# A change to a kernel

A Trainium2 kernel in raw Bass. Each change is traced through the code before it is run; then its result is given, and at the end why.

## The inputs

From the reference program:

~~~python
kernel_name = 'mk_adaln_d1_jaxref_r8_40eb1a'
~~~

The reference program's inputs, by name, type and shape:

~~~text
L0_attn_x: float32 [4, 1024, 128]
L0_attn_Wq: float32 [128, 1024]
L0_attn_bq: float32 [1024]
L0_attn_Wkv: float32 [128, 256]
L0_attn_bkv: float32 [256]
L0_attn_Wo: float32 [1024, 128]
L0_ffn_Wr: float32 [128, 32]
L0_ffn_br: float32 [32]
L0_ffn_Wg_s: float32 [128, 64]
L0_ffn_bg_s: float32 [64]
L0_ffn_Wu_s: float32 [128, 64]
L0_ffn_bu_s: float32 [64]
L0_ffn_Wd_s: float32 [64, 128]
L0_ffn_bd_s: float32 [128]
L0_ffn_Wg: float32 [32, 128, 64]
L0_ffn_bg: float32 [32, 64]
L0_ffn_Wu: float32 [32, 128, 64]
L0_ffn_bu: float32 [32, 64]
L0_ffn_Wd: float32 [32, 64, 128]
L0_ffn_bd: float32 [32, 128]
L0_c: float32 [4, 128]
L0_wmod: float32 [128, 768]
~~~

## The kernel

This version passes the check below. Parts that the changes do not touch are left out, as marked.

~~~python
import math
from contextlib import ExitStack
import numpy as np
import concourse.bass as bass
from concourse import mybir
F32 = mybir.dt.float32
F32R = mybir.dt.float32r
BF16 = mybir.dt.bfloat16
ALU = mybir.AluOpType
ACT = mybir.ActivationFunctionType
AX_X = mybir.AxisListType.X
P = 128
BATCH, TOKENS = 4, 1024
BLOCKS = TOKENS // P
HEADS = 8
HALF = 512
TILES = TOKENS // HALF
EXPERTS, INNER, TOP = 32, 64, 8
PAIRS = EXPERTS // 2
UNITS = PAIRS + 1
LN_EPS = 1e-5
MASKED = -1e30
SCALE = 1.0 / math.sqrt(P)
HI, LO = 0, 1
SHIFT_A, SCALE_A, GATE_A, SHIFT_F, SCALE_F, GATE_F = range(6)
PASSES = ((HI, HI), (LO, HI), (HI, LO))
ORDER = [3, 2, 1, 0, 7, 6, 5, 4]
PLACE = [ORDER.index(i) for i in range(BLOCKS)]
STEPS = [(0, j) for j in range(4)] + [(1, j) for j in range(8)]
NSTEP = len(STEPS)
PROB_AT = [P * i * (i + 1) // 2 for i in range(BLOCKS + 1)]
PE_A = [("project", 0), ("apply_prev", 10), ("apply_prev", 11), ("score", 7), ("turn", 0), ("score", 6), ("turn", 1),
        ("apply", 0), ("score", 5), ("turn", 2), ("apply", 1), ("score", 4), ("turn", 3), ("apply", 2)]
PE_B = [("score", 3), ("apply", 3), ("score", 2), ("turn", 4), ("turn", 5), ("project", 1), ("score", 1), ("turn", 6),
        ("apply", 4), ("score", 0), ("turn", 7), ("apply", 5), ("turn", 8), ("apply", 6), ("turn", 9),
        ("apply", 7), ("turn", 10), ("apply", 8), ("turn", 11), ("apply", 9)]
DVE_A = [("query", 0), ("out_prev", 1), ("max", 7), ("low", 0), ("max", 6), ("low", 1), ("inverse", 7), ("max", 5),
         ("inverse", 6), ("low", 2), ("max", 4), ("inverse", 5), ("low", 3), ("inverse", 4)]
DVE_B = [("max", 3), ("out", 0), ("max", 2), ("inverse", 3), ("low", 4), ("inverse", 2), ("max", 1),
         ("low", 5), ("query", 1), ("inverse", 1), ("max", 0), ("low", 6), ("inverse", 0)] + [
    ("low", s) for s in range(7, NSTEP)]
ACT_A = [("out_prev", 1), ("high", 0), ("exp", 7), ("high", 1), ("exp", 6), ("high", 2), ("exp", 5), ("high", 3),
         ("exp", 4)]
ACT_B = [("out", 0), ("exp", 3), ("high", 4), ("exp", 2), ("high", 5), ("exp", 1), ("high", 6), ("exp", 0)] + [
    ("high", s) for s in range(7, NSTEP)]
POOL_A = [("weights", 0), ("query", 0), ("norm", 7), ("norm", 6), ("norm", 5), ("norm", 4)]
POOL_B = [("norm", 3), ("norm", 2), ("query", 1), ("norm", 1), ("norm", 0)]
NEXT_HEAD = {("project", 0), ("project", 1), ("query", 0), ("query", 1), ("weights", 0)} | {
    (w, i) for w in ("score", "max", "exp", "inverse", "norm") for i in range(4)}
PE_TAIL = [("apply", 3), ("turn", 4), ("turn", 5), ("turn", 6), ("apply", 4), ("turn", 7), ("apply", 5),
           ("turn", 8), ("apply", 6), ("turn", 9), ("apply", 7), ("x", 0), ("turn", 10), ("apply", 8), ("x", 1),
           ("turn", 11), ("apply", 9), ("apply", 10), ("apply", 11), ("wo", 0), ("keys", 0), ("keys", 1),
           ("project", 0), ("values", 0), ("values", 1), ("project", 1), ("wo", 1), ("y", 0), ("score", 3),
           ("score", 2), ("wo", 2), ("score", 1), ("score", 0), ("y", 1)]
DVE_TAIL = [("stats", 0), ("out", 0), ("low", 4), ("low", 5), ("stats", 1), ("low", 6), ("aggregate", 0), ("low", 7),
            ("x", 0), ("low", 8), ("x", 1), ("low", 9), ("low", 10), ("low", 11), ("out", 1), ("k_sum", 0), ("k_sum", 1), ("query", 0),
            ("k_low", 0), ("k_low", 1), ("query", 1), ("v_low", 0), ("v_low", 1), ("y", 0), ("max", 3), ("max", 2),
            ("inverse", 3), ("inverse", 2), ("max", 1), ("max", 0), ("inverse", 1), ("inverse", 0), ("y", 1)]
ACT_TAIL = [("out", 0), ("high", 4), ("high", 5), ("high", 6), ("high", 7), ("high", 8), ("x", 0), ("high", 9),
            ("x", 1), ("high", 10), ("high", 11), ("out", 1), ("y", 0), ("k_high", 0), ("k_high", 1),
            ("v_high", 0), ("v_high", 1), ("exp", 3), ("exp", 2), ("y", 1), ("exp", 1), ("exp", 0)]
POOL_TAIL = [("rstd", 0), ("weights", 0), ("x", 0), ("x", 1), ("query", 0), ("query", 1), ("weights", 1), ("norm", 3), ("norm", 2),
             ("norm", 1), ("norm", 0)]
OLD_ROW = {"turn", "apply", "wo", "low", "high", "out"}
RING = 3
CHUNKS = [(0, 1), (1, 3), (3, 9), (9, UNITS)]
LAG = 2
def bass_adaln_attention_moe(nc, x_in, Wq, bq, Wkv, bkv, Wo, Wr, br, Wg_s, bg_s, Wu_s, bu_s, Wd_s, bd_s,
                             Wg, bg, Wu, bu, Wd, bd, c_in, wmod_in, eye_in, pe_in, mask_in, pick_in, out):
    with ExitStack() as ctx:
        def sb(name, shape, dt=F32):
            return ctx.enter_context(nc.sbuf_tensor(name, shape, dt))
        def psum(name, shape):
            return ctx.enter_context(nc.psum_tensor(name, shape, F32))
        def sem(name):
            return ctx.enter_context(nc.semaphore(name))
# ... lines 77 to 87 left out
        wo_hl = sb("wo_hl", [P, 2, HEADS, P], F32R)
# ... lines 89 to 107 left out
        yT = sb("yT", [P, 2, HALF])
# ... lines 109 to 132 left out
        oT_hl = arena[:, :].rearrange("p (a h t) -> p a h t", a=2, h=HEADS)
        w3_hl = arena[:, 0:6 * UNITS * P].rearrange("p (a m u n) -> p a m u n", a=2, m=3, u=UNITS)
        xn = yT[:, :, :].rearrange("p u (k e) -> p (u k) e", e=P)
        wo = qT[:, :].rearrange("p (h e) -> p h e", h=HEADS)
# ... lines 137 to 145 left out
        pick_raw = [wq[0:2 * EXPERTS, :, :], wo[0:2 * EXPERTS, :, :]]
        pick = qT_hl[0:2 * EXPERTS, :, :].rearrange("p a (u n) -> p (a u) n", n=P)
        turned = [psum("turned0", [P, HALF]), psum("turned1", [P, HALF])]
        mixed = psum("mixed", [P, HALF])
        project = psum("project", [P, HALF])
        scores = [psum("scores0", [P, 2 * HALF]), psum("scores1", [P, 2 * HALF])]
        y_ps = [mixed[:], scores[0][:, HALF:]]
        gate_ps = turned
        acc_ps = mixed
        misc_ps = project
        up_ps = [scores[0][:, 0:HALF], scores[0][:, HALF:]]
        weight_ps = [scores[1][:, 0:HALF], scores[1][:, HALF:]]
        mod_in = sem("mod_in")
# ... lines 159 to 186 left out
        q_sum = sem("q_sum")
# ... lines 188 to 198 left out
        o_high = sem("o_high")
        o_split = sem("o_split")
        y_mm = sem("y_mm")
        y_done = sem("y_done")
# ... lines 203 to 210 left out
        rstd2_done = sem("rstd2_done")
        xn2_done = sem("xn2_done")
# ... lines 213 to 236 left out
        CREDIT = 2
        def f32(ap):
            return ap.bitcast(F32)
        def row(b):
            return bass.ds(b, 1)
        def wait_apart(engine, loaded, count, *waits):
            known = [(signal, value if isinstance(value, int) else engine.to_reg(value)) for signal, value in waits]
            engine.wait_ge(loaded, count)
            for signal, value in known:
                engine.wait_ge(signal, value)
        def split3(pe, to, left, right, first=True, last=True):
            for n, (a, c) in enumerate(PASSES):
                mm = pe.matmul(to, left[a], right[c], start=first and n == 0, stop=last and n == 2)
            return mm
        def hl(ap, *at):
            return [ap[(slice(None), part) + at] for part in (HI, LO)]
        def is_first(t):
            return isinstance(t, int) and t == 0
# ... lines 255 to 294 left out
        ATTN_IN = 16 * 8
        FFN_IN = 16 * 15
        @block.gpsimd
        def _(pool):
# ... lines 299 to 310 left out
            def weights(n, h):
                pool.tensor_copy(wq_hl[:, HI, :], wq[:, row(h), :].rearrange("p a d -> p (a d)")).then_inc(wq_high, 1)
                wait_apart(pool, attn_in, ATTN_IN, (wq_high, n + 1))
                pool.tensor_tensor(wq_hl[:, LO, :], wq[:, row(h), :].rearrange("p a d -> p (a d)"),
                                   f32(wq_hl[:, HI, :]), ALU.subtract).then_inc(wq_split, 1)
            def query(n, u):
                at = slice(u * HALF, (u + 1) * HALF)
                wait_apart(pool, attn_in, ATTN_IN, (q_sum, CREDIT + 2 * n + u + 1))
                pool.tensor_scalar(qT_hl[:, HI, at], qT[:, at], 1.0, 1.0, ALU.mult, ALU.mult).then_inc(q_high, 1)
                pool.wait_ge(q_high, 2 * n + u + 1)
                pool.tensor_tensor(qT_hl[:, LO, at], qT[:, at], f32(qT_hl[:, HI, at]), ALU.subtract).then_inc(q_split, 1)
            def norm(n, i):
                wait_apart(pool, attn_in, ATTN_IN, (inverted, BLOCKS * n + PLACE[i] + 1))
                at = slice(PROB_AT[i], PROB_AT[i + 1])
                pool.tensor_scalar(probs[:, at], probs[:, at], rtotal[:, i:i + 1], 1.0, ALU.mult, ALU.mult)\
                    .then_inc(normed, 1)
            def segment(todo, n, h, more):
                for what, i in todo:
                    if (what, i) in NEXT_HEAD:
                        if more:
                            {"weights": lambda n, i: weights(n, h + 1), "norm": norm, "query": query}[what](n + 1, i)
                    else:
                        norm(n, i)
            def rstd_of(b):
                wait_apart(pool, attn_in, ATTN_IN, (ln_step, b * 3 + 3))
                pool.tensor_tensor(rstd[:], var_eps[:], minus_half[:], ALU.pow).then_inc(rstd_done, 1)
            def split_x(b, u):
                at = slice(u * HALF, (u + 1) * HALF)
                wait_apart(pool, attn_in, ATTN_IN, (hT_done, b * 2 + u + 1))
                pool.tensor_scalar(hT_hl[:, HI, at], hT[:, at], 1.0, 1.0, ALU.mult, ALU.mult).then_inc(hT_high, 1)
                pool.wait_ge(hT_high, b * 2 + u + 1)
                pool.tensor_tensor(hT_hl[:, LO, at], hT[:, at], f32(hT_hl[:, HI, at]), ALU.subtract)\
                    .then_inc(hT_split, 1)
            def prepare(b):
                for what, i in POOL_TAIL:
                    if what == "rstd":
                        rstd_of(b)
                    elif what == "x":
                        split_x(b, i)
                    elif what == "weights":
                        weights(b * HEADS + i, i)
                    else:
                        {"norm": norm, "query": query}[what](b * HEADS, i)
            def heads(b):
                first = b * HEADS
                segment(POOL_A[1:], first, 0, True)
                with pool.Fori(0, HEADS - 2) as h:
                    segment(POOL_B, first + h, h, True)
                    segment(POOL_A, first + (h + 1), h + 1, True)
                segment(POOL_B, first + (HEADS - 2), HEADS - 2, True)
                segment(POOL_A, first + (HEADS - 1), HEADS - 1, False)
# ... lines 362 to 370 left out
            def rstd2(t):
                wait_apart(pool, ffn_in, FFN_IN, (ln2_step, t * 3 + 3))
                pool.tensor_tensor(rstd[:, 0:4], var_eps[:, 0:4], minus_half[:, 0:4], ALU.pow).then_inc(rstd2_done, 1)
            def split_x2(t, r):
                wait_apart(pool, ffn_in, FFN_IN, (x2_done, t + 1))
                pool.tensor_scalar(x2T_hl[:, HI, r, :], x2T[:, r, :], 1.0, 1.0, ALU.mult, ALU.mult).then_inc(x2_high, 1)
                pool.wait_ge(x2_high, t + 1)
                pool.tensor_tensor(x2T_hl[:, LO, r, :], x2T[:, r, :], f32(x2T_hl[:, HI, r, :]), ALU.subtract)\
                    .then_inc(x2_split, 1)
            def split_hidden(g, r):
                wait_apart(pool, ffn_in, FFN_IN, (down_mm, CREDIT + g - 1), (hidden, g + 1))
                pool.tensor_scalar(act_hl[:, HI, r, :], hf[:, r, :], 1.0, 1.0, ALU.mult, ALU.mult).then_inc(act_high, 1)
                pool.wait_ge(act_high, g + 1)
                pool.tensor_tensor(act_hl[:, LO, r, :], hf[:, r, :], f32(act_hl[:, HI, r, :]), ALU.subtract)\
                    .then_inc(act_split, 1)
            def tile_body(b, u, more):
                t = b * TILES + u
                for p in range(UNITS):
                    split_hidden(t * UNITS + p, (u + p) % 2)
                    if more and p == 4:
                        rstd2(t + 1)
                    if more and p == 7:
                        split_x2(t + 1, (u + 1) % 2)
            rstd2(0)
            split_x2(0, 0)
            with pool.Fori(0, BATCH - 1) as b:
                tile_body(b, 0, True)
                tile_body(b, 1, True)
# ... lines 399 to 401 left out
        def _(dve):
# ... lines 403 to 416 left out
            dve.tensor_copy(mod[:].rearrange("p b j -> p j b"),
                            project[:, 0:6 * BATCH].rearrange("p (j b) -> p j b", j=6)).then_inc(dve_setup, 1)
            dve.wait_ge(dve_setup, 4)
            gates = list(enumerate((GATE_A, GATE_F)))
            for k, j in gates:
                last = dve.tensor_scalar(sign[:, k, :], mod[:, :, j], 0.0, 2.0, ALU.is_ge, ALU.mult)
            last.then_inc(dve_setup, 1)
            dve.wait_ge(dve_setup, 5)
            for k, j in gates:
                last = dve.scalar_tensor_tensor(floor[:, k, :], sign[:, k, :], -1.0, mod[:, :, j], ALU.add, ALU.mult)
            last.then_inc(dve_setup, 1)
            dve.wait_ge(dve_setup, 6)
            dve.tensor_scalar(floor[:], floor[:], 0.25, None, ALU.max).then_inc(dve_setup, 1)
# ... lines 430 to 432 left out
            for j in (SCALE_A, SCALE_F):
                last = dve.tensor_scalar(mod[:, :, j], mod[:, :, j], 1.0, None, ALU.add)
            last.then_inc(dve_setup, 1)
            dve.wait_ge(dve_setup, 8)
            def query(n, u):
                at = slice(u * HALF, (u + 1) * HALF)
                dve.wait_ge(q_split, CREDIT + 2 * n + u - 1)
                dve.wait_ge(q_mm, 2 * n + u + 1)
                return at
            def query_of(n, h, u):
                at = query(n, u)
                dve.scalar_tensor_tensor(qT[:, at], project[:], bqT[:, row(h)], peT[:, at], ALU.add, ALU.add)\
                    .then_inc(q_sum, 1)
            def maximum(n, i):
                k = PLACE[i]
                dve.wait_ge(score_mm, BLOCKS * n + k + 1)
                dve.tensor_reduce(nmax[:, i:i + 1], scores[k % 2][:, 0:P * (i + 1)], AX_X, ALU.max, negate=True)\
                    .then_inc(max_done, 1)
            def inverse(n, i):
                dve.wait_ge(exp_done, BLOCKS * n + PLACE[i] + 1)
                dve.reciprocal(rtotal[:, i:i + 1], total[:, i:i + 1]).then_inc(inverted, 1)
            def low(n, s):
                u, j = STEPS[s]
                at = slice(P * max(j - 4 * u, 0), HALF)
                dve.wait_ge(p_high, NSTEP * n + s + 1)
                dve.tensor_tensor(pT_hl[:, LO, s % RING, at], turned[s % 2][:, at], f32(pT_hl[:, HI, s % RING, at]),
                                  ALU.subtract).then_inc(p_split, 1)
            def out_low(n, h, u):
                at = slice(u * HALF, (u + 1) * HALF)
                dve.wait_ge(o_high, 2 * n + u + 1)
                dve.scalar_tensor_tensor(oT_hl[:, LO, row(h), at].rearrange("p a t -> p (a t)"), mixed[:], bkvT[:, 1:2],
                                         f32(oT_hl[:, HI, row(h), at].rearrange("p a t -> p (a t)")),
                                         ALU.add, ALU.subtract).then_inc(o_split, 1)
# ... lines 466 to 482 left out
            def statistics(b, u):
                if u == 0:
                    dve.tensor_copy(ln_mod[:], mod[:, row(b), SHIFT_A:SCALE_A + 1].rearrange("p a j -> p (a j)"))
                for k in range(4 * u, 4 * u + 4):
                    last = dve.bn_stats(stats[:, k, :], x[:, row(b * BLOCKS + k), :].rearrange("p a e -> p (a e)"))
                if u == 1:
                    last.then_inc(ln_step, 1)
            def aggregate(b):
                wait_apart(dve, x_first, 16, (ln_step, b * 3 + 1))
                for k in range(BLOCKS):
                    last = dve.bn_aggr(mv[:, k, :], stats[:, k, :])
                last.then_inc(ln_step, 1)
                dve.wait_ge(ln_step, b * 3 + 2)
                dve.tensor_scalar(var_eps[:], mv[:, :, 1], LN_EPS, None, ALU.add).then_inc(ln_step, 1)
            def normalise(b, u):
                if u == 0:
                    dve.wait_ge(rstd_done, b + 1)
                for k in range(4 * u, 4 * u + 4):
                    last = dve.tensor_scalar(xn[:, k, :], x[:, row(b * BLOCKS + k), :].rearrange("p a e -> p (a e)"),
                                             mv[:, k, 0:1], rstd[:, k:k + 1], ALU.subtract, ALU.mult)
                last.then_inc(xn_done, 1)
            def key_sum(b, u):
                at = slice(u * HALF, (u + 1) * HALF)
                dve.wait_ge(k_mm, b * 2 + u + 1)
                dve.scalar_tensor_tensor(kT[:, at], scores[0][:, at], bkvT[:, 0:1], peT[:, at], ALU.add, ALU.add)\
                    .then_inc(k_sum, 1)
            def key_low(b, u):
                at = slice(u * HALF, (u + 1) * HALF)
                dve.wait_ge(k_high, b * 2 + u + 1)
                dve.scalar_tensor_tensor(kT_hl[:, LO, at], kT[:, at], SCALE, f32(kT_hl[:, HI, at]),
                                         ALU.mult, ALU.subtract).then_inc(k_split, 1)
            def value_low(b, u):
                at = slice(u * HALF, (u + 1) * HALF)
                dve.wait_ge(v_high, b * 2 + u + 1)
                dve.tensor_tensor(v_hl[:, LO, at], turned[u][:], f32(v_hl[:, HI, at]), ALU.subtract)\
                    .then_inc(v_split, 1)
            def add_attention(b, u):
                dve.wait_ge(y_turned, b * 2 + u + 1)
                rows = x[:, bass.ds(b * BLOCKS + 4 * u, 4), :]
                dve.tensor_tensor(rows, y_ps[u].rearrange("p (k e) -> p k e", k=4), rows, ALU.add)\
                    .then_inc(x1_done, 1)
            def turn_row(b, old, new):
                n = (b + 1) * HEADS - 1
                if old:
                    dve.tensor_copy(cur[:, GATE_A:GATE_A + 1], mod[:, row(b), GATE_A:GATE_A + 1].rearrange("p a j -> p (a j)"))
                for what, i in DVE_TAIL:
                    if not (old if what in OLD_ROW or what == "y" else new):
                        continue
                    if what == "stats":
                        statistics(b + 1, i)
                    elif what == "aggregate":
                        aggregate(b + 1)
                    elif what == "query":
                        query_of(n + 1, 0, i)
                    elif what == "out":
                        out_low(n, HEADS - 1, i)
                    elif what in ("max", "inverse"):
                        {"max": maximum, "inverse": inverse}[what](n + 1, i)
                    elif what == "low":
                        low(n, i)
                    elif what == "y":
                        add_attention(b, i)
                    else:
                        {"x": normalise, "k_sum": key_sum, "k_low": key_low, "v_low": value_low}[what](b + 1, i)
            def heads(b):
                first = b * HEADS
                segment(DVE_A, first, 0, True, False)
                with dve.Fori(0, HEADS - 2) as h:
                    segment(DVE_B, first + h, h, True, True)
                    segment(DVE_A, first + (h + 1), h + 1, True, True)
                segment(DVE_B, first + (HEADS - 2), HEADS - 2, True, True)
                segment(DVE_A, first + (HEADS - 1), HEADS - 1, False, True)
# ... lines 555 to 562 left out
            def stats2(t, b):
                dve.wait_ge(x1_done, CREDIT + 2 * BATCH)
                dve.tensor_copy(ln_mod[:], mod[:, row(b), SHIFT_F:SCALE_F + 1].rearrange("p a j -> p (a j)"))
                for k in range(4):
                    last = dve.bn_stats(stats[:, k, :], x[:, row(t * 4 + k), :].rearrange("p a e -> p (a e)"))
                last.then_inc(ln2_step, 1)
                wait_apart(dve, ffn_in, FFN_IN, (ln2_step, t * 3 + 1))
                for k in range(4):
                    last = dve.bn_aggr(mv[:, k, :], stats[:, k, :])
                last.then_inc(ln2_step, 1)
                dve.wait_ge(ln2_step, t * 3 + 2)
                dve.tensor_scalar(var_eps[:, 0:4], mv[:, 0:4, 1], LN_EPS, None, ALU.add).then_inc(ln2_step, 1)
            def normalise2(t):
                dve.wait_ge(rstd2_done, t + 1)
                for k in range(4):
                    last = dve.tensor_scalar(xn[:, k, :], x[:, row(t * 4 + k), :].rearrange("p a e -> p (a e)"),
                                             mv[:, k, 0:1], rstd[:, k:k + 1], ALU.subtract, ALU.mult)
                last.then_inc(xn2_done, 1)
            def add_br(t):
                dve.wait_ge(logit_mm, t + 1)
                for k in range(4):
                    last = dve.tensor_tensor(lg[:, k, :], misc_ps[:, k * EXPERTS:(k + 1) * EXPERTS], br_rows[:], ALU.add)
                last.then_inc(logit_done, 1)
            def route(t):
                wait_apart(dve, ffn_in, FFN_IN, (aff_done, t + 1))
                for k in range(4):
                    last = dve.max(top[:, k, :], aff[:, k, :])
                last.then_inc(route_step, 1)
                wait_apart(dve, ffn_in, FFN_IN, (route_step, t * 4 + 1))
                for k in range(4):
                    dve.match_replace(rest[:, k, :], top[:, k, :], aff[:, k, :], 0.0)
                dve.tensor_reduce(top_sum[:], top[:], AX_X, ALU.add).then_inc(route_step, 1)
                dve.wait_ge(route_step, t * 4 + 2)
                dve.tensor_tensor(chosen[:], aff[:], rest[:], ALU.subtract)
                dve.tensor_scalar(top_eps[:], top_sum[:], 1e-9, None, ALU.add).then_inc(route_step, 1)
                dve.wait_ge(route_step, t * 4 + 3)
                dve.reciprocal(top_inv[:], top_eps[:]).then_inc(route_step, 1)
                dve.wait_ge(route_step, t * 4 + 4)
                for k in range(4):
                    for c in range(2):
                        last = dve.tensor_scalar(weight2[:, k, c * EXPERTS:(c + 1) * EXPERTS], chosen[:, k, :],
                                                 top_inv[:, k:k + 1], None, ALU.mult)
                last.then_inc(weight_done, 1)
            def split_weight(t, r):
                dve.wait_ge(weight_turned, t + 1)
                dve.tensor_copy(weightT[:, r, :], misc_ps[0:2 * EXPERTS, :]).then_inc(weight_high, 1)
                dve.wait_ge(weight_high, t + 1)
                dve.tensor_tensor(weightT[EXPERTS:, r, :], misc_ps[EXPERTS:2 * EXPERTS, :],
                                  f32(weightT[EXPERTS:, r, :]), ALU.subtract).then_inc(weight_split, 1)
            def hidden_of(t, p, r):
                g = t * UNITS + p
                dve.wait_ge(silu_done, g + 1)
                dve.wait_ge(up_mm, g + 1)
                if p == PAIRS:
                    dve.wait_ge(act_split, CREDIT + g - 1)
                    dve.scalar_tensor_tensor(hf[:, r, :], up_ps[r], b2[:, 1, p:p + 1], gs[:, r, :], ALU.add, ALU.mult)\
                        .then_inc(hidden, 1)
                    return
                dve.scalar_tensor_tensor(prod[:, r, :], up_ps[r], b2[:, 1, p:p + 1], gs[:, r, :], ALU.add, ALU.mult)\
                    .then_inc(prod_done, 1)
                dve.wait_ge(act_split, CREDIT + g - 1)
                dve.wait_ge(prod_done, t * PAIRS + p + 1)
                dve.tensor_tensor(hf[:, r, :], prod[:, r, :], weight_ps[r], ALU.mult).then_inc(hidden, 1)
            def gate_of(b):
                dve.wait_ge(y2_done, b * TILES + 1)
                dve.tensor_copy(cur[:, GATE_F:], mod[:, row(b), GATE_F:].rearrange("p a j -> p (a j)"))
                dve.tensor_tensor(gate_bds[:], mod[:, row(b), GATE_F:].rearrange("p a j -> p (a j)"), bds[:], ALU.mult)\
                    .then_inc(gate_cur, 1)
            def add_out(t):
                dve.wait_ge(y2_turned, t + 1)
                rows = x[:, bass.ds(t * 4, 4), :]
                dve.tensor_tensor(rows, misc_ps[:].rearrange("p (k e) -> p k e", k=4), rows, ALU.add)\
                    .then_inc(out_done, 1)
            def tile_body(b, u, more):
                t = b * TILES + u
                r1 = (u + 1) % 2
                for p in range(LAG + 1, UNITS):
                    hidden_of(t, p, (u + p) % 2)
                    if p == 3 and u == 0:
                        gate_of(b)
                    if more:
                        if p == 3:
                            stats2(t + 1, b + u)
                        if p == 5:
                            normalise2(t + 1)
                        if p == 9:
                            add_br(t + 1)
                        if p == 11:
                            route(t + 1)
                        if p == 13:
                            split_weight(t + 1, r1)
                if more:
                    for p in range(LAG + 1):
                        hidden_of(t + 1, p, (r1 + p) % 2)
                add_out(t)
            dve.wait_ge(ffn_in, FFN_IN)
            dve.memset(f32(bd_l[:]), 0.0)
            dve.tensor_copy(bd_h[:], bd2[:]).then_inc(bd_high, 1)
            dve.wait_ge(bd_high, 1)
            dve.tensor_tensor(bd_l[0:EXPERTS, :], bd2[0:EXPERTS, :], f32(bd_h[0:EXPERTS, :]), ALU.subtract)\
                .then_inc(bd_split, 1)
            stats2(0, 0)
            normalise2(0)
            n = 0
            for a, c in CHUNKS:
                for m in range(3):
                    n += 1
                    dve.wait_ge(w_high, n)
                    dve.tensor_tensor(w3_hl[:, LO, m, a:c, :], w3[:, m, a:c, :], f32(w3_hl[:, HI, m, a:c, :]),
                                      ALU.subtract).then_inc(w_split, 1)
                if a == 0:
                    add_br(0)
                    route(0)
                    split_weight(0, 0)
            for p in range(LAG + 1):
                hidden_of(0, p, p % 2)
            with dve.Fori(0, BATCH - 1) as b:
                tile_body(b, 0, True)
                tile_body(b, 1, True)
# ... lines 682 to 684 left out
        def _(act):
# ... lines 686 to 688 left out
            def exponent(n, i):
                k = PLACE[i]
                act.wait_ge(max_done, BLOCKS * n + k + 1)
                act.activation(probs[:, PROB_AT[i]:PROB_AT[i + 1]], scores[k % 2][:, 0:P * (i + 1)], ACT.Exp,
                               bias=nmax[:, i:i + 1], accum_out=total[:, i:i + 1]).then_inc(exp_done, 1)
            def high(n, s):
                u, j = STEPS[s]
                at = slice(P * max(j - 4 * u, 0), HALF)
                act.wait_ge(applied, NSTEP * n + s + 1)
                act.wait_ge(p_turned, NSTEP * n + s + 1)
                act.activation(pT_hl[:, HI, s % RING, at], turned[s % 2][:, at], ACT.Copy).then_inc(p_high, 1)
            def out_high(n, h, u):
                at = slice(u * HALF, (u + 1) * HALF)
                wait_apart(act, attn_in, ATTN_IN, (applied, RING + NSTEP * n + (4, 12)[u]))
                act.activation(oT_hl[:, HI, row(h), at].rearrange("p a t -> p (a t)"), mixed[:], ACT.Identity,
                               bias=bkvT[:, 1:2]).then_inc(o_high, 1)
            def segment(todo, n, h, more, prev):
                for what, i in todo:
                    if what == "exp":
# ... lines 708 to 717 left out
            def modulate(b, u):
                at = slice(u * HALF, (u + 1) * HALF)
                act.wait_ge(x_turned, b * 2 + u + 1)
                act.activation(hT[:, at], scores[0][:, at], ACT.Identity, bias=ln_mod[:, 0:1],
                               scale=ln_mod[:, 1:2]).then_inc(hT_done, 1)
            def key_high(b, u):
                at = slice(u * HALF, (u + 1) * HALF)
                act.wait_ge(k_sum, b * 2 + u + 1)
                act.activation(kT_hl[:, HI, at], kT[:, at], ACT.Copy, scale=SCALE).then_inc(k_high, 1)
            def value_high(b, u):
                at = slice(u * HALF, (u + 1) * HALF)
                act.wait_ge(v_mm, b * 2 + u + 1)
                act.activation(v_hl[:, HI, at], turned[u][:], ACT.Copy).then_inc(v_high, 1)
            def gated(b, u):
                act.wait_ge(y_mm, b * 2 + u + 1)
                act.activation(yT[:, u, :], scores[1][:, u * HALF:(u + 1) * HALF], ACT.Identity,
                               scale=cur[:, GATE_A:GATE_A + 1]).then_inc(y_done, 1)
            def turn_row(b, old, new):
                n = (b + 1) * HEADS - 1
                for what, i in ACT_TAIL:
                    if not (old if what in OLD_ROW or what == "y" else new):
                        continue
                    if what == "exp":
                        exponent(n + 1, i)
                    elif what == "out":
                        out_high(n, HEADS - 1, i)
                    elif what == "high":
                        high(n, i)
                    elif what == "y":
                        gated(b, i)
                    else:
                        {"x": modulate, "k_high": key_high, "v_high": value_high}[what](b + 1, i)
            def heads(b):
                first = b * HEADS
                segment(ACT_A, first, 0, True, False)
                with act.Fori(0, HEADS - 2) as h:
                    segment(ACT_B, first + h, h, True, True)
                    segment(ACT_A, first + (h + 1), h + 1, True, True)
                segment(ACT_B, first + (HEADS - 2), HEADS - 2, True, True)
                segment(ACT_A, first + (HEADS - 1), HEADS - 1, False, True)
# ... lines 758 to 765 left out
            def modulate2(t, r):
                act.wait_ge(x2_turned, t + 1)
                act.activation(x2T[:, r, :], misc_ps[:], ACT.Identity, bias=ln_mod[:, 0:1], scale=ln_mod[:, 1:2])\
                    .then_inc(x2_done, 1)
            def affinity(t):
                act.wait_ge(logit_done, t + 1)
                act.activation(aff[:], lg[:], ACT.Sigmoid).then_inc(aff_done, 1)
            def silu(t, p, r):
                g = t * UNITS + p
                if p >= 2 or not is_first(t):
                    act.wait_ge(hidden, g - 1)
                act.wait_ge(gate_mm, g + 1)
                act.activation(gs[:, r, :], gate_ps[r][:], ACT.Silu, bias=b2[:, 0, p:p + 1]).then_inc(silu_done, 1)
            def gated_out(t, b):
                act.wait_ge(gate_cur, b + 1)
                act.wait_ge(down_mm, CREDIT + (t + 1) * UNITS)
                act.activation(yT[:, 1, :], acc_ps[:], ACT.Identity, bias=gate_bds[:], scale=cur[:, GATE_F:])\
                    .then_inc(y2_done, 1)
            def tile_body(b, u, more):
                t = b * TILES + u
                r1 = (u + 1) % 2
                for p in range(LAG + 1, UNITS):
                    silu(t, p, (u + p) % 2)
                    if more and p == 6:
                        modulate2(t + 1, r1)
                    if more and p == 10:
                        affinity(t + 1)
                if more:
                    for p in range(2):
                        silu(t + 1, p, (r1 + p) % 2)
                gated_out(t, b)
                if more:
# ... lines 798 to 812 left out
        def _(pe):
# ... lines 814 to 817 left out
            for j in range(6):
                mm = pe.matmul(project[:, j * BATCH:(j + 1) * BATCH], wmod[:, j * P:(j + 1) * P], cT[:, 3, :],
                               start=True, stop=True)
            mm.then_inc(mod_mm, 1)
            pe.wait_ge(attn_in, ATTN_IN)
            pe.wait_ge(pool_setup, 5)
            def project_q(n, u):
                at = slice(u * HALF, (u + 1) * HALF)
                pe.wait_ge(wq_split, n + 1)
                pe.wait_ge(q_sum, CREDIT + 2 * n + u)
                split3(pe, project[:], hl(wq_hl), hl(hT_hl, at)).then_inc(q_mm, 1)
            def score(n, i, wait=True):
                k, u = PLACE[i], i // 4
                pe.wait_ge(q_split, CREDIT + 2 * n + u + 1)
                if wait:
                    pe.wait_ge(exp_done, BLOCKS * n + k - 1)
                width = P * (i + 1)
                diagonal = slice(P * i, width)
                for c in range(0, width, HALF):
                    at = slice(c, min(c + HALF, width))
                    q, kk = hl(qT_hl, slice(P * i, P * (i + 1))), hl(kT_hl, at)
                    pe.matmul(scores[k % 2][:, at], q[HI], kk[HI], start=True, stop=False)
                    if at.stop == width:
                        pe.matmul(scores[k % 2][:, diagonal], eye_b[:], mask_b[:], start=False, stop=False)
                    pe.matmul(scores[k % 2][:, at], q[HI], kk[LO], start=False, stop=False)
                    mm = pe.matmul(scores[k % 2][:, at], q[LO], kk[HI], start=False, stop=True)
                mm.then_inc(score_mm, 1)
            def turn(n, s):
                u, j = STEPS[s]
                pe.wait_ge(normed, BLOCKS * n + 4 * (u + 1))
                pe.wait_ge(p_split, CREDIT + NSTEP * n + s - 1)
                for i in range(max(j, 4 * u), 4 * (u + 1)):
                    mm = pe.transpose(turned[s % 2][:, P * (i - 4 * u):P * (i - 4 * u + 1)],
                                      probs[:, PROB_AT[i] + P * j:PROB_AT[i] + P * (j + 1)], eye[:])
                mm.then_inc(p_turned, 1)
            def apply(n, s):
                u, j = STEPS[s]
                at = slice(P * max(j - 4 * u, 0), HALF)
                pe.wait_ge(p_split, CREDIT + NSTEP * n + s + 1)
                if j == 0:
                    pe.wait_ge(o_split, CREDIT + 2 * n + u)
                values = hl(v_hl, slice(P * j, P * (j + 1)))
                split3(pe, mixed[:, at], values, [pT_hl[:, a, s % RING, at] for a in (HI, LO)],
                       first=(j == 0), last=(j == 4 * u + 3)).then_inc(applied, 1)
            def segment(todo, n, more, prev):
                for what, i in todo:
                    if what == "apply_prev":
                        if prev:
                            apply(n - 1, i)
                        continue
                    m = n + 1 if (what, i) in NEXT_HEAD else n
                    if (what, i) in NEXT_HEAD and not more:
                        continue
                    {"score": score, "turn": turn, "apply": apply, "project": project_q}[what](m, i)
            def turn_x(b, u):
                pe.wait_ge(xn_done, b * 2 + u + 1)
                for k in range(4 * u, 4 * u + 4):
                    mm = pe.transpose(scores[0][:, P * k:P * (k + 1)], xn[:, k, :], eye[:])
                mm.then_inc(x_turned, 1)
            def keys(b, u):
                at = slice(u * HALF, (u + 1) * HALF)
                pe.wait_ge(hT_split, b * 2 + u + 1)
                split3(pe, scores[0][:, at], hl(wkv_hl, slice(0, P)), hl(hT_hl, at)).then_inc(k_mm, 1)
            def values(b, u):
                for k in range(4 * u, 4 * u + 4):
                    mm = split3(pe, turned[u][:, P * (k - 4 * u):P * (k - 4 * u + 1)],
                                hl(hT_hl, slice(P * k, P * (k + 1))), hl(wkv_hl, slice(P, 2 * P)))
                mm.then_inc(v_mm, 1)
            def project_out(b, part):
                u = min(part, 1)
                if part < 2:
                    pe.wait_ge(o_split, CREDIT + b * 2 * HEADS + 2 * HEADS - 1 + u)
                at = slice(u * HALF, (u + 1) * HALF)
                for h in (range(HEADS), range(HEADS // 2), range(HEADS // 2, HEADS))[part]:
                    mm = split3(pe, scores[1][:, at], hl(wo_hl, h), hl(oT_hl, h, at),
                                first=(h == 0), last=(h == HEADS - 1))
                if part != 1:
                    mm.then_inc(y_mm, 1)
            def turn_y(b, u):
                pe.wait_ge(y_done, b * 2 + u + 1)
                for k in range(4):
                    mm = pe.transpose(y_ps[u][:, P * k:P * (k + 1)], yT[:, u, P * k:P * (k + 1)], eye[:])
                mm.then_inc(y_turned, 1)
            def turn_row(b, old, new):
                n = (b + 1) * HEADS - 1
                for what, i in PE_TAIL:
                    if not (old if what in OLD_ROW or what == "y" else new):
                        continue
                    if what in ("turn", "apply"):
                        {"turn": turn, "apply": apply}[what](n, i)
                    elif what in ("wo", "y"):
                        {"wo": project_out, "y": turn_y}[what](b, i)
                    elif what == "project":
                        project_q(n + 1, i)
                    elif what == "score":
                        if i == 3:
                            pe.wait_ge(k_split, b * 2 + 4)
                        if i == 2 and old:
                            pe.wait_ge(y_done, b * 2 + 1)
                        score(n + 1, i, wait=PLACE[i] >= 2)
                    else:
                        {"x": turn_x, "keys": keys, "values": values}[what](b + 1, i)
            def heads(b):
                first = b * HEADS
                pe.wait_ge(v_split, 2 * b + 2)
                segment(PE_A[:1], first, True, False)
                pe.wait_ge(x1_done, CREDIT + 2 * b)
                segment(PE_A[1:], first, True, False)
                with pe.Fori(0, HEADS - 2) as h:
                    segment(PE_B, first + h, True, True)
                    segment(PE_A, first + (h + 1), True, True)
                segment(PE_B, first + (HEADS - 2), True, True)
                segment(PE_A, first + (HEADS - 1), False, True)
# ... lines 931 to 936 left out
            def turn_x2(t):
                pe.wait_ge(xn2_done, t + 1)
                for k in range(4):
                    mm = pe.transpose(misc_ps[:, P * k:P * (k + 1)], xn[:, k, :], eye[:])
                mm.then_inc(x2_turned, 1)
            def logits(t, r):
                pe.wait_ge(x2_done, t + 1)
                for k in range(4):
                    mm = pe.matmul(misc_ps[:, EXPERTS * k:EXPERTS * (k + 1)], x2T[:, r, P * k:P * (k + 1)], wr[:],
                                   start=True, stop=True)
                mm.then_inc(logit_mm, 1)
            def turn_weights(t):
                wait_apart(pe, pool_setup, 5, (weight_done, t + 1))
                for k in range(4):
                    mm = pe.transpose(misc_ps[0:2 * EXPERTS, P * k:P * (k + 1)], weight2[:, k, :], eye[:])
                mm.then_inc(weight_turned, 1)
            def up_gate(t, g, p, q, r):
                if p == 0:
                    pe.wait_ge(x2_split, t + 1)
                    pe.wait_ge(weight_split, t + 1)
                pe.wait_ge(silu_done, g - 1) if p >= 2 or not is_first(t) else None
                right = [x2T_hl[:, a, q, :] for a in (HI, LO)]
                split3(pe, gate_ps[r][:], hl(w3_hl, 0, p), right).then_inc(gate_mm, 1)
                if p >= 2 or not is_first(t):
                    pe.wait_ge(hidden, g - 1)
                if p < PAIRS:
                    pe.matmul(weight_ps[r], pick[:, p, :], weightT[:, q, :], start=True, stop=True)
                split3(pe, up_ps[r], hl(w3_hl, 1, p), right).then_inc(up_mm, 1)
            def down(t, g, p, q, r):
                if p == 0:
                    pe.wait_ge(y2_done, t + 1)
                    pe.matmul(acc_ps[:], bd_h[:], weightT[:, q, :], start=True, stop=False)
                    pe.matmul(acc_ps[:], bd_l[:], weightT[:, q, :], start=False, stop=False)
                pe.wait_ge(act_split, CREDIT + g + 1)
                mm = split3(pe, acc_ps[:], hl(w3_hl, 2, p), [act_hl[:, a, r, :] for a in (HI, LO)],
                            first=False, last=(p == PAIRS)).then_inc(down_mm, 1)
                return mm
            def turn_out(t):
                pe.wait_ge(y2_done, t + 2)
                for k in range(4):
                    mm = pe.transpose(misc_ps[:, P * k:P * (k + 1)], yT[:, 1, P * k:P * (k + 1)], eye[:])
                mm.then_inc(y2_turned, 1)
            def tile_body(b, u, more):
                t = b * TILES + u
                q, q1 = u % 2, (u + 1) % 2
                for p in range(LAG + 1, UNITS):
                    up_gate(t, t * UNITS + p, p, q, (u + p) % 2)
                    down(t, t * UNITS + p - LAG, p - LAG, q, (u + p) % 2)
                    if more:
                        if p == 6:
                            turn_x2(t + 1)
                        if p == 8:
                            logits(t + 1, q1)
                        if p == 12:
                            turn_weights(t + 1)
                for p in range(LAG):
                    if more:
                        up_gate(t + 1, (t + 1) * UNITS + p, p, q1, (q1 + p) % 2)
                    down(t, t * UNITS + UNITS - LAG + p, UNITS - LAG + p, q, (u + UNITS - LAG + p) % 2)
                if more:
# ... lines 997 to 1017 left out
_INS = ['L0_attn_x', 'L0_attn_Wq', 'L0_attn_bq', 'L0_attn_Wkv', 'L0_attn_bkv', 'L0_attn_Wo', 'L0_ffn_Wr',
        'L0_ffn_br', 'L0_ffn_Wg_s', 'L0_ffn_bg_s', 'L0_ffn_Wu_s', 'L0_ffn_bu_s', 'L0_ffn_Wd_s', 'L0_ffn_bd_s',
        'L0_ffn_Wg', 'L0_ffn_bg', 'L0_ffn_Wu', 'L0_ffn_bu', 'L0_ffn_Wd', 'L0_ffn_bd', 'L0_c', 'L0_wmod']
_OUTS = [((BATCH, TOKENS, P), 'float32')]
# ... lines 1022 to 1049 left out
def kernel(**inputs):
# ... lines 1051 to 1056 left out
    for name, a in [(name, laid_out(name, _np.asarray(inputs[name]))) for name in _INS] + list(constants().items()):
        a = _np.ascontiguousarray(a)
        arrays[f"in_{name}_dram"] = a
        args.append(nc.dram_tensor(f"in_{name}_dram", a.shape, _mybir.dt.from_np(a.dtype), kind="ExternalInput").ap())
    for i, (shape, dtype) in enumerate(_OUTS):
        dt = _mybir.dt.from_np(_np.dtype(dtype))
        args.append(nc.dram_tensor(f"out_{i}_dram", shape, dt, kind="ExternalOutput").ap())
# ... lines 1064 to 1068 left out
~~~

## The check

Each version is built for the chip and then run in the instruction-level simulator with its race detector on. The run must end, and the outputs must be finite and agree with the reference within bounds. A version can fail by a data race, a semaphore race, a deadlock, NaN or inf, wrong values, a read of memory that it has not written, or a refusal by the build. The simulator fills memory that was never written with NaN and refuses most reads of bytes that still belong to an earlier tile. The race detector takes semaphore waits and drains, with what follows from them, as order. Queue order serves between TensorE's matmuls and transposes, except in the row-tile case below; on another engine it does not order a compute instruction's write after an earlier compute instruction's read, whatever the distance. It also counts as data races, when nothing orders them, two engines on one PSUM bank and 32-partition quadrant, reads included; two matmuls from different row tiles of one tiling mode into one bank and quadrant; and two Pool instructions in which different Q7 cores both read or both write the same 16 partitions, the cores being counted from each operand's start partition. A wait on an engine's compute instruction covers its earlier compute instructions. Most reads of SBUF or PSUM bytes last written under another tensor's name are refused, padding included.

## Change 1, to the kernel above

~~~diff
--- before.py
+++ after.py
@@ -47,11 +47,11 @@
 POOL_B = [("norm", 3), ("norm", 2), ("query", 1), ("norm", 1), ("norm", 0)]
 NEXT_HEAD = {("project", 0), ("project", 1), ("query", 0), ("query", 1), ("weights", 0)} | {
     (w, i) for w in ("score", "max", "exp", "inverse", "norm") for i in range(4)}
-PE_TAIL = [("apply", 3), ("turn", 4), ("turn", 5), ("turn", 6), ("apply", 4), ("turn", 7), ("apply", 5),
+PE_TAIL = [("apply", 3), ("wo", 0), ("turn", 4), ("turn", 5), ("wo", 1), ("turn", 6), ("apply", 4), ("turn", 7), ("apply", 5),
            ("turn", 8), ("apply", 6), ("turn", 9), ("apply", 7), ("x", 0), ("turn", 10), ("apply", 8), ("x", 1),
-           ("turn", 11), ("apply", 9), ("apply", 10), ("apply", 11), ("wo", 0), ("keys", 0), ("keys", 1),
-           ("project", 0), ("values", 0), ("values", 1), ("project", 1), ("wo", 1), ("y", 0), ("score", 3),
-           ("score", 2), ("wo", 2), ("score", 1), ("score", 0), ("y", 1)]
+           ("turn", 11), ("apply", 9), ("apply", 10), ("apply", 11), ("wo", 2), ("wo", 3), ("keys", 0),
+           ("keys", 1), ("project", 0), ("values", 0), ("values", 1), ("project", 1), ("wo", 4), ("wo", 5), ("y", 0),
+           ("score", 3), ("score", 2), ("wo", 6), ("wo", 7), ("score", 1), ("score", 0), ("y", 1)]
 DVE_TAIL = [("stats", 0), ("out", 0), ("low", 4), ("low", 5), ("stats", 1), ("low", 6), ("aggregate", 0), ("low", 7),
             ("x", 0), ("low", 8), ("x", 1), ("low", 9), ("low", 10), ("low", 11), ("out", 1), ("k_sum", 0), ("k_sum", 1), ("query", 0),
             ("k_low", 0), ("k_low", 1), ("query", 1), ("v_low", 0), ("v_low", 1), ("y", 0), ("max", 3), ("max", 2),
@@ -149,6 +149,7 @@
         mixed = psum("mixed", [P, HALF])
         project = psum("project", [P, HALF])
         scores = [psum("scores0", [P, 2 * HALF]), psum("scores1", [P, 2 * HALF])]
+        wo_ps = [project[:], scores[1][:, HALF:]]
         y_ps = [mixed[:], scores[0][:, HALF:]]
         gate_ps = turned
         acc_ps = mixed
@@ -387,9 +388,9 @@
                 t = b * TILES + u
                 for p in range(UNITS):
                     split_hidden(t * UNITS + p, (u + p) % 2)
-                    if more and p == 4:
+                    if more and p == 5:
                         rstd2(t + 1)
-                    if more and p == 7:
+                    if more and p == 9:
                         split_x2(t + 1, (u + 1) % 2)
             rstd2(0)
             split_x2(0, 0)
@@ -566,28 +567,32 @@
                 for k in range(4):
                     last = dve.bn_stats(stats[:, k, :], x[:, row(t * 4 + k), :].rearrange("p a e -> p (a e)"))
                 last.then_inc(ln2_step, 1)
+            def aggregate2(t):
                 wait_apart(dve, ffn_in, FFN_IN, (ln2_step, t * 3 + 1))
                 for k in range(4):
                     last = dve.bn_aggr(mv[:, k, :], stats[:, k, :])
                 last.then_inc(ln2_step, 1)
                 dve.wait_ge(ln2_step, t * 3 + 2)
                 dve.tensor_scalar(var_eps[:, 0:4], mv[:, 0:4, 1], LN_EPS, None, ALU.add).then_inc(ln2_step, 1)
-            def normalise2(t):
-                dve.wait_ge(rstd2_done, t + 1)
-                for k in range(4):
+            def normalise2(t, ks):
+                if 0 in ks:
+                    dve.wait_ge(rstd2_done, t + 1)
+                for k in ks:
                     last = dve.tensor_scalar(xn[:, k, :], x[:, row(t * 4 + k), :].rearrange("p a e -> p (a e)"),
                                              mv[:, k, 0:1], rstd[:, k:k + 1], ALU.subtract, ALU.mult)
-                last.then_inc(xn2_done, 1)
+                if 3 in ks:
+                    last.then_inc(xn2_done, 1)
             def add_br(t):
                 dve.wait_ge(logit_mm, t + 1)
                 for k in range(4):
                     last = dve.tensor_tensor(lg[:, k, :], misc_ps[:, k * EXPERTS:(k + 1) * EXPERTS], br_rows[:], ALU.add)
                 last.then_inc(logit_done, 1)
-            def route(t):
+            def top_eight(t):
                 wait_apart(dve, ffn_in, FFN_IN, (aff_done, t + 1))
                 for k in range(4):
                     last = dve.max(top[:, k, :], aff[:, k, :])
                 last.then_inc(route_step, 1)
+            def choose(t):
                 wait_apart(dve, ffn_in, FFN_IN, (route_step, t * 4 + 1))
                 for k in range(4):
                     dve.match_replace(rest[:, k, :], top[:, k, :], aff[:, k, :], 0.0)
@@ -597,6 +602,7 @@
                 dve.tensor_scalar(top_eps[:], top_sum[:], 1e-9, None, ALU.add).then_inc(route_step, 1)
                 dve.wait_ge(route_step, t * 4 + 3)
                 dve.reciprocal(top_inv[:], top_eps[:]).then_inc(route_step, 1)
+            def weigh(t):
                 dve.wait_ge(route_step, t * 4 + 4)
                 for k in range(4):
                     for c in range(2):
@@ -643,13 +649,21 @@
                     if more:
                         if p == 3:
                             stats2(t + 1, b + u)
-                        if p == 5:
-                            normalise2(t + 1)
-                        if p == 9:
+                        if p == 4:
+                            aggregate2(t + 1)
+                        if p == 6:
+                            normalise2(t + 1, (0, 1))
+                        if p == 7:
+                            normalise2(t + 1, (2, 3))
+                        if p == 10:
                             add_br(t + 1)
-                        if p == 11:
-                            route(t + 1)
+                        if p == 12:
+                            top_eight(t + 1)
                         if p == 13:
+                            choose(t + 1)
+                        if p == 14:
+                            weigh(t + 1)
+                        if p == 16:
                             split_weight(t + 1, r1)
                 if more:
                     for p in range(LAG + 1):
@@ -662,7 +676,8 @@
             dve.tensor_tensor(bd_l[0:EXPERTS, :], bd2[0:EXPERTS, :], f32(bd_h[0:EXPERTS, :]), ALU.subtract)\
                 .then_inc(bd_split, 1)
             stats2(0, 0)
-            normalise2(0)
+            aggregate2(0)
+            normalise2(0, range(4))
             n = 0
             for a, c in CHUNKS:
                 for m in range(3):
@@ -672,7 +687,9 @@
                                       ALU.subtract).then_inc(w_split, 1)
                 if a == 0:
                     add_br(0)
-                    route(0)
+                    top_eight(0)
+                    choose(0)
+                    weigh(0)
                     split_weight(0, 0)
             for p in range(LAG + 1):
                 hidden_of(0, p, p % 2)
@@ -730,7 +747,7 @@
                 act.activation(v_hl[:, HI, at], turned[u][:], ACT.Copy).then_inc(v_high, 1)
             def gated(b, u):
                 act.wait_ge(y_mm, b * 2 + u + 1)
-                act.activation(yT[:, u, :], scores[1][:, u * HALF:(u + 1) * HALF], ACT.Identity,
+                act.activation(yT[:, u, :], wo_ps[u], ACT.Identity,
                                scale=cur[:, GATE_A:GATE_A + 1]).then_inc(y_done, 1)
             def turn_row(b, old, new):
                 n = (b + 1) * HEADS - 1
@@ -786,9 +803,9 @@
                 r1 = (u + 1) % 2
                 for p in range(LAG + 1, UNITS):
                     silu(t, p, (u + p) % 2)
-                    if more and p == 6:
+                    if more and p == 8:
                         modulate2(t + 1, r1)
-                    if more and p == 10:
+                    if more and p == 12:
                         affinity(t + 1)
                 if more:
                     for p in range(2):
@@ -884,14 +901,17 @@
                                 hl(hT_hl, slice(P * k, P * (k + 1))), hl(wkv_hl, slice(P, 2 * P)))
                 mm.then_inc(v_mm, 1)
             def project_out(b, part):
-                u = min(part, 1)
-                if part < 2:
-                    pe.wait_ge(o_split, CREDIT + b * 2 * HEADS + 2 * HEADS - 1 + u)
-                at = slice(u * HALF, (u + 1) * HALF)
-                for h in (range(HEADS), range(HEADS // 2), range(HEADS // 2, HEADS))[part]:
-                    mm = split3(pe, scores[1][:, at], hl(wo_hl, h), hl(oT_hl, h, at),
-                                first=(h == 0), last=(h == HEADS - 1))
-                if part != 1:
+                u, h = part // 4, part % 4 * 2
+                at = slice(u * HALF, (u + 1) * HALF)
+                if part == 0:
+                    pe.wait_ge(q_sum, CREDIT + b * 2 * HEADS + 2 * HEADS)
+                if part == 3:
+                    pe.wait_ge(o_split, CREDIT + b * 2 * HEADS + 2 * HEADS - 1)
+                if part == 4:
+                    pe.wait_ge(o_split, CREDIT + b * 2 * HEADS + 2 * HEADS)
+                for k in (h, h + 1):
+                    mm = split3(pe, wo_ps[u], hl(wo_hl, k), hl(oT_hl, k, at), first=(k == 0), last=(k == HEADS - 1))
+                if h + 2 == HEADS:
                     mm.then_inc(y_mm, 1)
             def turn_y(b, u):
                 pe.wait_ge(y_done, b * 2 + u + 1)
@@ -908,12 +928,12 @@
                     elif what in ("wo", "y"):
                         {"wo": project_out, "y": turn_y}[what](b, i)
                     elif what == "project":
+                        if i == 0 and old:
+                            pe.wait_ge(y_done, b * 2 + 1)
                         project_q(n + 1, i)
                     elif what == "score":
                         if i == 3:
                             pe.wait_ge(k_split, b * 2 + 4)
-                        if i == 2 and old:
-                            pe.wait_ge(y_done, b * 2 + 1)
                         score(n + 1, i, wait=PLACE[i] >= 2)
                     else:
                         {"x": turn_x, "keys": keys, "values": values}[what](b + 1, i)
@@ -983,11 +1003,11 @@
                     up_gate(t, t * UNITS + p, p, q, (u + p) % 2)
                     down(t, t * UNITS + p - LAG, p - LAG, q, (u + p) % 2)
                     if more:
-                        if p == 6:
+                        if p == 8:
                             turn_x2(t + 1)
-                        if p == 8:
+                        if p == 10:
                             logits(t + 1, q1)
-                        if p == 12:
+                        if p == 15:
                             turn_weights(t + 1)
                 for p in range(LAG):
                     if more:
~~~

### Trace

1. Hunks in order.
- `PE_TAIL`: "wo" goes from 3 parts to 8. Parts 0 and 1 move up beside the turns, 2 and 3 stand before keys, 4 and 5 after project 1, 6 and 7 after score 2.
- `wo_ps`: half 0 goes to bank `project`, half 1 stays in the upper bank of `scores[1]`.
- Pool `tile_body`: rstd2 p 4→5, split_x2 7→9.
- DVE: `stats2` gives up `aggregate2`; `normalise2` takes `ks`; `route` becomes `top_eight`, `choose`, `weigh`. Semaphores ln2_step, rstd2_done, xn2_done, route_step.
- DVE `tile_body`: new places 3, 4, 6, 7, 10, 12, 13, 14, 16. The prologue calls all pieces.
- ACT `gated` reads `wo_ps[u]`; modulate2 6→8, affinity 10→12.
- PE `project_out`: new waits on q_sum and o_split; y_mm per half.
- PE `turn_row`: the y_done wait moves from score 2 to project 0.
- PE `tile_body`: turn_x2 8, logits 10, turn_weights 15.

2. Part arithmetic. `u, h = part // 4, part % 4 * 2`: parts 0..3 give u=0 and h=0,2,4,6; parts 4..7 give u=1 with the same h. `first=(k == 0)` holds in parts 0 and 4, `last` in 3 and 7. `if h + 2 == HEADS` increments y_mm in parts 3 and 7, two per batch, which matches `act.wait_ge(y_mm, b * 2 + u + 1)`.

3. Can part 0 overwrite `project` while DVE still reads the last query sum? For b=0 the last head is n=7. Its `query_of` calls raise q_sum to CREDIT+16. Part 0 waits for `CREDIT + b * 2 * HEADS + 2 * HEADS` = CREDIT+16. For b=3 this is CREDIT+64, and head 31 gives 2·32. The bank is free exactly then. The next head's project comes later on PE, so the wait needs nothing from the future.

4. Does anything clear the half-built sum in `project`? By the Trainium skill's PSUM page, a `first_mm` clears has_written bits over the whole bank and the written quadrants. Between parts 0 and 3 PE issues turns (`turned`), applies (`mixed`) and x (`scores[0]`). None touches `project`. For half 1, parts 4..7 sit in `scores[1]` columns 512..1023. Between them, y 0 writes `mixed`, score 3 has PLACE 0 and writes `scores[0]` 0..511, and score 2 has PLACE 1 and writes `scores[1]` 0..383, the lower bank. Both groups survive.

5. Are the oT_hl operands written before parts 0 to 2, which have no o_split wait? `apply(n, 0)` had `pe.wait_ge(o_split, CREDIT + 2 * n + u)`, 14 real increments at n=7: heads 0..6, both halves. DVE's out_low waited on o_high, so the HI part follows too. Part 3 reads heads 6 and 7 and waits CREDIT+15, which is head 7 half 0. Part 4 waits CREDIT+16, and parts 5..7 follow it. Parts 0 to 2 touch heads 0..5 in columns 0..511, while ACT and DVE are writing head 7 only.

6. Who reads `project` after part 3, and what holds the next write? ACT `gated(b, 0)` waits y_mm 2b+1 and raises y_done to 2b+1. PE `project_q(n+1, 0)` is now preceded by `pe.wait_ge(y_done, b * 2 + 1)`. With new false there is no project; the next writer is turn_x2(0), behind xn2_done, behind `x1_done, CREDIT + 2 * BATCH`, behind y_turned and y_done. With old false there are no wo parts, so skipping the wait is consistent.

7. Removed wait on score 2. It protected ACT's read of `scores[1]` lower bank by gated(b,0), which no longer exists. The previous use there is score 4 of the old head (PLACE 7); its exp is behind inverted, normed and the PE turn waits. ACT's gated(b,1) and PE's parts 6 and 7 use the upper bank, while DVE max 2 and exp 2 use the lower: separate banks. The upper bank's old readers are covered by the same normed chain before part 4.

8. yT is also xn. `gated(b, 0)` writes yT half 0; PE's x 0 and x 1 precede part 3, and the y_mm wait covers them. Half 1 is written after part 7, later still.

9. Does the row hang? ACT: out 1 needs apply 11, which PE issues before part 2; then y 0 needs part 3, which needs DVE out 0, early in DVE_TAIL. PE keys need hT_split, from ACT x, ahead of ACT y 0. PE project 0 needs ACT y 0, whose inputs are all earlier on PE. DVE out 1 precedes query 0, so part 4's o_split is met without anything after project 1. DVE y 0 needs y_turned, which PE issues after part 5. No cycle.

10. FFN, t+1 prepared inside tile t, PE p from 3 to 16. DVE p=3 stats2, p=4 aggregate2 (ln2_step 3(t+1)+1, then +2, +3). Pool p=5 rstd2 waits for +3 after split_hidden(5), which needs hidden(5), issued by DVE before its p=6 action. DVE p=6 `normalise2(t + 1, (0, 1))` waits rstd2_done; (2, 3) reuses that order and increments xn2_done once, since `3 in ks`. PE p=8 turns, and the count covers the earlier k=0,1 writes.

11. Middle trip. ACT modulate2 follows silu(8), whose gate_mm PE issues before turn_x2. PE logits at 10 wait x2_done; Pool split_x2 at 9 waits the same. DVE add_br at 10 needs up_gate(10) and logits(10), both without later DVE work. ACT affinity at 12 needs logit_done, then DVE top_eight at 12 follows silu(12). choose at 13 keeps waits 1..3, weigh at 14 keeps wait 4; four route_step increments per tile, as before. PE turn_weights at 15 needs weight_done from p=14, whose hidden(14) needs up_gate(14).

12. Last trip. UNITS=17, so p=16 is reached and split_weight runs there. It needs weight_turned from PE p=15. PE's tail up_gate(t+1,0) waits weight_split t+2; hidden(16) needs up_gate(16), silu(16) and Pool's split_hidden(14), all reachable before the tail. Pool split_hidden(16) needs down(14), issued by PE at p=16. No wait closes on itself.

13. misc_ps hand-overs: turn_x2 follows DVE's prior add_out through xn2_done; logits follow ACT's read through x2_done; turn_weights follow add_br through weight_done; turn_out follows split_weight, because up_gate(t+1,0) waited weight_split (the call of turn_out itself is in left-out lines). weightT slot r1 was last read by PE in tile t-1, and DVE's up_mm waits in tile t cover those reads.

14. Scratch reuse on DVE with actions spread apart: `top` to `choose` keeps its route_step wait; weight2 and chosen are rewritten only after weight_turned of the previous tile; mv, stats and var_eps are separated by ln2_step and rstd2_done. ln_mod is rewritten at p=3 after logit_mm of the earlier tile, which follows x2_done. The prologue runs stats2, aggregate2, `normalise2(0, range(4))`, then top_eight, choose, weigh in the old order; 0 and 3 are both in that range.

15. Operands: PE writes and ACT reads PSUM `project` in fp32, both legal, 512 columns in one bank. No new storage is allocated. The tail of PE's tile_body and the outer calls are partly left out and are not guessed at.

16. Weighing: no fault was found on any traced path. The riskiest new access is part 0 writing `project` early in the row, closed by `pe.wait_ge(q_sum, CREDIT + b * 2 * HEADS + 2 * HEADS)` on entry and by `pe.wait_ge(y_done, b * 2 + 1)` before project 0 on exit. The forecast is that the check will be met.

Verdict before the run: it passes the check (chance of passing: 92 in 100).

### Result

The version passed the check.

## Why change 1 passed

A near version failed with a data race:

~~~text
PsumBankConflict: PSUM bank conflict (core 0): PE WRITE(mixed) and the earlier DVE READ(mixed) both use PSUM bank 2, partitions 0-31, and nothing orders them: the earlier instruction is DVE instruction #1178 and engine PE is only synchronized with DVE instructions through #1177.
[cut]
~~~

From that version to this one (the hunks that bear on the fault; 10 others are left out):

~~~diff
--- before.py
+++ after.py
@@ -892,5 +908,5 @@
                 if part == 3:
                     pe.wait_ge(o_split, CREDIT + b * 2 * HEADS + 2 * HEADS - 1)
-                if part == 7:
+                if part == 4:
                     pe.wait_ge(o_split, CREDIT + b * 2 * HEADS + 2 * HEADS)
                 for k in (h, h + 1):
~~~

The fragile place is `turn_y(b, 0)`, which writes `y_ps[0]`, that is `mixed`. DVE's `out_low` for half 1 reads the same bank as `mixed[:]`. In this version part 4 waits `o_split` at `CREDIT + b * 2 * HEADS + 2 * HEADS` and stands before `("y", 0)` on PE, so that read has ended.

The near version had the same wait under `if part == 7:`, and `("wo", 7)` comes after `("y", 0)`. The message names this kind of pair: PE WRITE(mixed) against an earlier DVE READ(mixed), with PE synchronized one instruction short.

Rows with a next batch were covered anyway. `project_q(n + 1, 1)` waits for the `q_sum` of `("query", 0)`, which DVE issues after `("out", 1)`, and the check lets a wait cover earlier instructions of that engine. In the last row, where `new` is false, project is skipped, so the pair is likely there. Neither `y_mm` nor ACT's `y_done` implies that DVE has finished reading.

The rule comes from the check's text and the message, and the Trainium skill's PSUM page has the same one: two engines on one bank and quadrant need a semaphore between them.

The early write of `project` is held by the `q_sum` wait in part 0, and its reuse by `pe.wait_ge(y_done, b * 2 + 1)`.

On a chip. No chip run of this version is shown, and a pass in the simulator leaves that open.

The trace in hindsight. The forecast was right. Steps 3 and 6 closed the new use of `project`, and steps 10 to 14 the spread expert-stage work. The gap is the bank `mixed`: step 4 names y 0 writing it, but only for the accumulation bits. Step 5 treats part 4's wait as a guard of `oT_hl` alone, although it also orders DVE's half 1 read of `mixed` before `turn_y(b, 0)`. Step 16 therefore ranked another access as riskiest. Step 13 used the call of `turn_out`, which is in left-out lines, and said so. The pass settles in the simulator that the moved waits form no cycle.

To carry over. When a matmul part that carries a semaphore wait is split or moved, list every later write on that queue that leaned on the wait, such as a transpose into a reused PSUM bank, and recheck it in the last row, where next-batch waits are skipped.
